# A change to a kernel

A Trainium2 kernel in raw Bass. Each change is traced through the code before it is run; then its result is given, and at the end why.

## The inputs

The reference program's inputs, by name, type and shape:

~~~text
L0_attn_hidden_states: float32 [2, 1024, 1024]
L0_attn_Wqkv: float32 [3072, 1024]
L0_attn_q_ln_w: float32 [1024]
L0_attn_q_ln_b: float32 [1024]
L0_attn_k_ln_w: float32 [1024]
L0_attn_k_ln_b: float32 [1024]
L0_attn_Wout: float32 [1024, 1024]
L0_ffn_weight_real: float32 [1024, 1024]
L0_ffn_bias: float32 [1024]
~~~

## The kernel

This version passes the check below. Parts that the changes do not touch are left out, as marked.

~~~python
from contextlib import ExitStack
import concourse.bass as bass
from concourse import mybir
F32, F16, BF16, U16 = mybir.dt.float32, mybir.dt.float16, mybir.dt.bfloat16, mybir.dt.uint16
ALU = mybir.AluOpType
ACT = mybir.ActivationFunctionType
AX = mybir.AxisListType.X
P = 128
BATCH, SEQ, DM = 2, 1024, 1024
HEADS, DH = 32, 32
TOK = BATCH * SEQ
NT = TOK // P
KT = DM // P
QT = SEQ // P
HALF = 512
# ... lines 16 to 19 left out
VW = 2 * DH + 1
# ... lines 21 to 25 left out
def stored(j):
    return 16 * j + 16
def tile_loop(eng, step):
    step(0, 0, 0, first=True)
    with eng.Fori(0, NT // 2 - 1) as it:
# ... lines 31 to 33 left out
def staggered_loop(eng, step):
    for t in range(2):
        step(t, t, 0, t)
    with eng.Fori(1, NT // 2 - 1) as it:
# ... lines 38 to 41 left out
def build_program(nc, x, wqkv_t, wout_t, wffn_t, ffn_bias, q_w, q_b, k_w, k_b,
                  ident_h, ident_b, mask_nat, mask_tr, q_extra, k_extra, out):
    q_scr = nc.dram_tensor("q_scr", [HEADS, 2 * DH, TOK], F16, kind="Internal").ap()
    k_scr = nc.dram_tensor("k_scr", [HEADS, 2 * DH, TOK], F16, kind="Internal").ap()
    raw_scr = nc.dram_tensor("raw_scr", [NT, P, HEADS, VW], F32, kind="Internal").ap()
    v_scr = nc.dram_tensor("v_scr", [NT, P, HEADS * VW], F16, kind="Internal").ap()
    base_scr = nc.dram_tensor("base_scr", [NT, P, DM], F32, kind="Internal").ap()
    ctx = ExitStack()
    with ctx:
        WORDS = 52864
        arena = ctx.enter_context(nc.sbuf_tensor("arena", [P, WORDS], F32))
        small = ctx.enter_context(nc.sbuf_tensor("small", [P, 288], F32))
        def f32(at, n):
            return arena[:, at:at + n]
        def f16(at, n):
            return arena[:, at:at + n // 2].bitcast(F16)
        at = 0
        idh = f16(at, P); at += P // 2
        idb = arena[:, at:at + P // 2].bitcast(BF16); at += P // 2
        mnat = arena[:, at:at + P // 2].bitcast(BF16); at += P // 2
        mtr = arena[:, at:at + P // 2].bitcast(BF16); at += P // 2
# ... lines 63 to 74 stand in the diff
        xh = [f16(split_at + s * DM, DM) for s in range(2)]
        xl = [f16(split_at + s * DM + DM // 2, DM) for s in range(2)]
        qhl = [f16(split_at + s * DM, 2 * DM).rearrange("p (h s d) -> p h s d", h=HEADS, s=2)
               for s in range(2)]; at += 2 * DM
        turn_at = at
        fb = [f32(turn_at + s * DM, DM) for s in range(2)]
        tbuf = [f16(turn_at + s * DM, 2 * DM).rearrange("p (j t) -> p j t", j=HEADS // 2)
                for s in range(2)]; at += 4 * DM
        vst_at = at
        alpha = f32(vst_at, DM)
        vst = [f16(vst_at + s * HEADS * VW // 2, HEADS * VW).rearrange("p (h c) -> p h c", h=HEADS)
               for s in range(2)]; at += HEADS * VW
        ln_at = at
        ln_w = {"q": f32(at, DM), "k": f32(at + DM, DM)}; at += 2 * DM
        ln_b = {"q": f32(at, DM), "k": f32(at + DM, DM)}; at += 2 * DM
        assert at <= WORDS, at
        XNT_AT, W0_AT, W1_AT = START, START + KT * TOK, START + KT * TOK + KT * DM
        VTILE = HEADS * VW // 2
# ... lines 93 to 103 stand in the diff
        ph = [v.bitcast(BF16)[:, 1:2 * PCOLS:2] for v in p32]
        pl = [f16(v + PCOLS, PCOLS) for v in p_at]
# ... lines 106 to 129 stand in the diff
        var_eps = [small[:, 28 + s:29 + s] for s in range(2)]
        rs = [small[:, 30 + s:31 + s] for s in range(2)]
        nb = [small[:, 32 + s:33 + s] for s in range(2)]
        expo, eps_x, eps_qk, plus_sx, minus_sx = (small[:, c:c + 1] for c in range(44, 49))
        plain = [small[:, 49 + s:50 + s] for s in range(2)]
        minus = [small[:, 51 + s:52 + s] for s in range(2)]
        negm = [small[:, 56 + 8 * s:64 + 8 * s].bitcast(F16) for s in range(2)]
        rrow = [small[:, 72 + P // 2 * s:72 + P // 2 * (s + 1)].bitcast(F16) for s in range(2)]
        recc = [small[:, 200 + HEADS * s:200 + HEADS * (s + 1)] for s in range(2)]
        ps = ctx.enter_context(nc.psum_tensor("ps", [P, 8, HALF], F32))
        def banks(b, n):
            return ps[:, b:b + n, :].rearrange("p b n -> p (b n)")
        def bank16(b):
            return ps[:, b, :].bitcast(F16)
        def sem(name):
            return ctx.enter_context(nc.semaphore(name))
        const_ld = sem("const_ld")
        bc_ld = sem("bc_ld")
        bias_ld = sem("bias_ld")
        wf_ld = [sem(f"wf_ld{j}") for j in range(KT)]
        x_ld = [sem(f"x_ld{s}") for s in range(2)]
# ... lines 151 to 153 left out
        v_st = [sem(f"v_st{s}") for s in range(2)]
        v_ld = [sem(f"v_ld{b}") for b in range(BATCH)]
# ... lines 156 to 159 left out
        raw_ld = [sem(f"raw_ld{s}") for s in range(2)]
        base_ld = [sem(f"base_ld{s}") for s in range(2)]
        out_st = [sem(f"out_st{s}") for s in range(2)]
        setup = sem("setup")
        ones_set = sem("ones_set")
        alpha_set = sem("alpha_set")
        nb_part = sem("nb_part")
        w_hi = sem("w_hi")
# ... lines 168 to 174 stand in the diff
        ve_done = sem("ve_done")
        pow_done = sem("pow_done")
        rstd_done = sem("rstd_done")
        xn_done = sem("xn_done")
        xh_done = sem("xh_done")
        xl_done = sem("xl_done")
        xt_done = sem("xt_done")
        xth_out = sem("xth_out")
        xtl_out = sem("xtl_out")
        mm_done = sem("mm_done")
# ... lines 185 to 199 left out
        plp_done = sem("plp_done")
        plv_done = sem("plv_done")
# ... lines 202 to 215 left out
        w_src = [None, wqkv_t[:, 0:DM], wqkv_t[:, DM:2 * DM], wqkv_t[:, 2 * DM:3 * DM], wout_t]
        F, Q, K, V, WO = range(5)
        LNQ = {Q: "q", K: "k"}
        STEPS = 2 * HEADS
        NAT = [[(0, 0, P, 0), (1, 0, 2 * P, P)], [(2, 0, 3 * P, 0)], [(3, 0, 4 * P, 0)]]
        for i in range(4, QT):
            NAT += [[(i, 0, HALF, 0)], [(i, HALF, P * (i + 1) - HALF, 0)]]
        NB = len(NAT) + 1
        SC = []
        for t in range(QT):
            SC += [(t, max(q0, P * t), q0 + HALF - max(q0, P * t))
                   for q0 in range(P * t // HALF * HALF, SEQ, HALF)]
        NS = len(SC)
        LAST_SC = [max(c for c, x in enumerate(SC) if x[0] == t) for t in range(QT)]
        RB = 3
# ... lines 231 to 236 stand in the diff
            return c if n[1] == 0 else c - 1 + (c >= ROW_AT)
        def row_item(n):
            return NB - 1 if n[1] == STEPS - 1 else NB + ROW_AT - 1
        def step_no(n, per_step=1, more=0):
            return n[0] * (4 * per_step) + (n[1] * per_step + more)
        block = ctx.enter_context(nc.Block())
        @block.sync
        def _(sp):
            def load_x(t, p, j):
                sp.wait_ge(xn_done, slot_free(t))
                sp.dma_start(xc[p], x[bass.ds(t * P, P), :]).then_inc(x_ld[p], 16)
            def load_w(blk, t, p, j):
                sp.wait_ge(w_hi, slot_free(t + NT * (blk - 1)))
                sp.wait_ge(w_lo, slot_free(t + NT * (blk - 1)))
                sp.dma_start(stage[p], w_src[blk][bass.ds(j * P, P), p * HALF:(p + 1) * HALF])\
                  .then_inc(w_ld[p], 16)
            def store_base(t, p):
                sp.wait_ge(mm_out, ready(t))
                sp.dma_start(base_scr[bass.ds(t, 1), :, :].rearrange("o p n -> p (o n)"), fb[p])\
                  .then_inc(base_st[p], 16)
            for t in range(2):
                load_x(t, t, 0)
            for dst, src in ((idh, ident_h), (idb.bitcast(U16), ident_b), (mnat.bitcast(U16), mask_nat),
                             (mtr.bitcast(U16), mask_tr)):
# ... lines 261 to 283 stand in the diff
                        load_w(blk, j * 2 + p, p, j)
            def store_v(t, p):
                sp.wait_ge(vl_done, ready(t))
                sp.dma_start(v_scr[bass.ds(t, 1), :, :].rearrange("o p n -> p (o n)"),
                             vst[p].rearrange("p h c -> p (h c)")).then_inc(v_st[p], 16)
            def load_head(n):
                s, b, h = n[1] % STACKS, n[1] % 2, n[0] * 2 + n[1] // 2
                toks = slice(b * SEQ, (b + 1) * SEQ)
                sp.wait_ge(st_done, step_no(n, NS, NS))
                hq = q_scr[bass.ds(h, 1), :, toks].rearrange("o r t -> (o r) t")
                hk = k_scr[bass.ds(h, 1), :, toks].rearrange("o r t -> (o r) t")
                ex = k_extra[bass.ds(h, 1), :, :].rearrange("o r t -> (o r) t")
# ... lines 296 to 301 left out
            def load_row(n):
                sp.wait_ge(nat_out, step_no(n, NB, ready(row_item(n), RB)))
                sp.dma_start(qs[n[1] % STACKS][0:1, :], rrow[n[1] % 2][0:QT, :])\
                  .then_inc(r_ld[n[1] % 2], 16)
            def store_raw(n, half):
                b, h = n[1] % 2, n[0] * 2 + n[1] // 2
                tile = b * QT + 4 * half
                sp.wait_ge(raw_out, step_no(n, 2, ready(half)))
                sp.dma_start(raw_scr[tile:tile + 4, :, bass.ds(h, 1), :]
                             .rearrange("i p o c -> p i (o c)"),
                             raw[half].rearrange("p (i c) -> p i c", c=VW)).then_inc(raw_st[half], 16)
            def load_v(t, n):
                sp.dma_start(f16(v_at[t], n * HEADS * VW).rearrange("p (t c) -> p t c", t=n),
                             v_scr[t:t + n].rearrange("t p c -> p t c")).then_inc(v_ld[t // QT], 16)
            for t in range(2):
                load_w(WO, t, t, 0)
            for s in range(2):
                sp.wait_ge(t_st[s], stored(NT))
            for s in range(STACKS):
                sp.dma_start(ks[s][0:DH], q_extra).then_inc(extra_ld, 16)
                sp.dma_start(qs[s][0:DH], q_extra).then_inc(extra_ld, 16)
            sp.wait_ge(extra_ld, 16 * 2 * STACKS)
# ... lines 324 to 338 stand in the diff
            for s in range(2):
                sp.wait_ge(v_st[s], stored(NT // 2))
            load_v(QT, 4)
            load_v(QT + 4, 3)
            load_v(NT - 1, 1)
            def four_steps(i):
                for r in range(4):
# ... lines 346 to 349 left out
            with sp.Fori(0, STEPS // 4 - 1) as i:
                four_steps(i)
            for n in range(STEPS - 4, STEPS - 1):
                if n < STEPS - 2:
# ... lines 354 to 356 left out
            def load_tile(t, p):
                sp.wait_ge(osum_done, slot_free(t))
                sp.wait_ge(recc_done, slot_free(t))
                sp.dma_start(rawc[p].rearrange("p h c -> p (h c)"),
                             raw_scr[bass.ds(t, 1), :, :, :].rearrange("o p h c -> p (o h c)"))\
                  .then_inc(raw_ld[p], 16)
            def load_base(t, p):
                sp.wait_ge(c_out, slot_free(t))
                sp.dma_start(basec[p], base_scr[bass.ds(t, 1), :, :].rearrange("o p n -> p (o n)"))\
                  .then_inc(base_ld[p], 16)
                sp.dma_start(xres[p], x[bass.ds(t * P, P), :]).then_inc(base_ld[p], 16)
            def store_out(t, p):
                sp.wait_ge(c_out, ready(t))
                sp.dma_start(out[bass.ds(t * P, P), :], outc[p]).then_inc(out_st[p], 16)
            sp.wait_ge(pv_done, 2 * (STEPS - 1) + 4)
            for half in range(2):
                sp.wait_ge(raw_st[half], stored(STEPS - 1))
            for t in range(2):
                load_tile(t, t)
            sp.dma_start(bias, ffn_bias.partition_broadcast(P)).then_inc(bias_ld, 16)
            for half in range(2):
                store_raw((0, STEPS - 1), half)
            for t in range(2):
                load_base(t, t)
            for half in range(2):
                sp.wait_ge(raw_st[half], stored(STEPS))
            def c_step(t, p, last=False):
                if not last:
# ... lines 385 to 388 left out
            with sp.Fori(1, NT // 2 - 1) as j:
# ... lines 390 to 392 left out
            c_step(NT - 1, 1, last=True)
            for p in range(2):
                store_out(NT - 2 + p, p)
            for p in range(2):
                sp.wait_ge(out_st[p], stored(NT // 2))
        @block.gpsimd
        def _(pool):
# ... lines 400 to 405 left out
            def variance_plus(g, p, eps):
                pool.wait_ge(stats, ready(g))
                nc.gpsimd.tensor_tensor(var_eps[p], mv[p][:, 1:2], eps, ALU.add).then_inc(ve_done, 1)
                pool.wait_ge(ve_done, g + 1)
            def f_step(t, p):
                variance_plus(t, p, eps_x)
                nc.gpsimd.tensor_tensor(plain[p], var_eps[p], expo, ALU.pow).then_inc(pow_done, 1)
                pool.wait_ge(pow_done, t + 1)
                pool.wait_ge(xn_done, slot_free(t))
                nc.gpsimd.tensor_tensor(minus[p], plain[p], minus_sx, ALU.mult)
                nc.gpsimd.tensor_tensor(rs[p], plain[p], plus_sx, ALU.mult).then_inc(nb_part, 1)
                pool.wait_ge(nb_part, t + 1)
# ... lines 418 to 429 stand in the diff
            for blk in (Q, K):
                def qk_step(t, p, j, first=False):
                    g, q = t + NT * blk, t + NT * (blk - 1)
                    variance_plus(g, p, eps_qk)
                    pool.wait_ge(u_done, slot_free(q))
                    nc.gpsimd.tensor_tensor(rs[p], var_eps[p], expo, ALU.pow).then_inc(rstd_done, 1)
                    pool.wait_ge(hi_done, ready(q))
                    nc.gpsimd.tensor_tensor(qhl[p][:, :, 1, :],
                                            u[p].rearrange("p (h d) -> p h d", h=HEADS),
                                            qhl[p][:, :, 0, :], ALU.subtract).then_inc(lo_done, 1)
                tile_loop(pool, qk_step)
            for s in range(2):
                pool.wait_ge(base_st[s], stored(NT // 2))
            for s in range(2):
# ... lines 444 to 458 stand in the diff
                nc.gpsimd.tensor_tensor(basec[p], basec[p], bias, ALU.add).then_inc(resid_done, 1)
            def c_step(t, p, j, first=False):
                pool.wait_ge(osum_done, ready(t))
                pool.wait_ge(recc_done, ready(t))
                o = oc[p].rearrange("p (h d) -> p h d", h=HEADS)
                nc.gpsimd.tensor_tensor(o, o, recc[p].rearrange("p (h o) -> p h o", o=1)
# ... lines 465 to 471 stand in the diff
        def _(act):
            for s in (w_hi, xn_done, xh_done, xth_out, hi_done, qt_out, vh_done, raw_out,
                      oh_done, oth_out):
                act.sem_inc(s, RING)
            act.sem_inc(exp_done, RB)
            for s in (*t_st, *v_st, *raw_st):
                act.sem_inc(s, 16)
            def split_hi(blk, t, p, j):
                act.wait_ge(w_ld[p], j * 16 + (16 * KT * (blk - 1) + 16))
                nc.scalar.activation(wsl[blk % 2][:, bass.ds(j, 1), 0, p * HALF:(p + 1) * HALF]
                                     .rearrange("p o n -> p (o n)"), stage[p], ACT.Copy, scale=SW)\
# ... lines 483 to 489 stand in the diff
                act.wait_ge(x_ld[p], j * 16 + 16)
                act.wait_ge(rstd_done, ready(t))
                act.wait_ge(xl_done, slot_free(t))
                nc.scalar.activation(u[p], xc[p], ACT.Identity, bias=nb[p], scale=rs[p])\
                  .then_inc(xn_done, 1)
                act.wait_ge(xn_done, ready(t))
                act.wait_ge(xt_done, slot_free(t))
# ... lines 497 to 507 stand in the diff
                for p in range(2):
                    xt_high(j * 2 + p - 1, 1 - p)
                    split_hi(Q, j * 2 + p, p, j)
                    normalize_x(j * 2 + p, p, j)
            xt_high(NT - 1, 1)
            def turn_out(scr, q, t, p, stores):
                act.wait_ge(qt_done, ready(q))
                act.wait_ge(t_st[p], stored(stores))
                half = HEADS // 4
                for c in range(2):
                    ins = nc.scalar.activation(
                        tbuf[p][:, c * half:(c + 1) * half, :],
                        bank16(4 + 2 * p + c).rearrange("p (j t) -> p j t", t=P), ACT.Copy)
                ins.then_inc(qt_out, 1)
                act.wait_ge(qt_out, ready(q))
                dst = scr.rearrange("h r t -> (h r) t").rearrange("(j p) t -> p j t", p=P)
                act.dma_start(dst[:, :, bass.ds(t * P, P)], tbuf[p]).then_inc(t_st[p], 16)
            for s in range(2):
                act.wait_ge(base_st[s], stored(NT // 2))
            for blk in (Q, K):
                act.wait_ge(mm_done, NT * blk)
                def qk_step(t, p, j, first=False):
                    q = t + NT * (blk - 1)
                    split_hi(blk + 1, t, p, j)
                    if not first:
                        before = (j if p else j - 1) + NT // 2 * (blk - 1)
                        turn_out({Q: q_scr, K: k_scr}[blk], q - 1, t - 1, 1 - p, before)
# ... lines 535 to 542 left out
            act.wait_ge(mm_done, NT * V)
            act.wait_ge(ones_v, 2)
            def v_step(t, p, j, first=False):
                split_hi(WO, t, p, j)
                if first:
                    turn_out(k_scr, 2 * NT - 1, NT - 1, 1, NT - 1)
                act.wait_ge(mm_out, ready(t + NT * V))
                act.wait_ge(v_st[p], stored(j))
# ... lines 551 to 553 left out
            def exps(n, c):
                p = n[1] % 2
                t, q0, w = SC[c]
                act.wait_ge(st_done, step_no(n, NS, c + 1 + STACKS * NS))
                if c == 0:
                    act.wait_ge(pv_done, step_no(n, 2, 2))
                at = OFF[t] + q0 - P * t
                nc.scalar.activation(p32[p][:, at:at + w], ps[:, SCB[c % RB], q0 % HALF:q0 % HALF + w],
                                     ACT.Exp, scale=SCALE).then_inc(exp_done, 1)
            def raw_copy(n, half):
                act.wait_ge(pv_done, step_no(n, 2, half + 5))
                act.wait_ge(raw_st[half], step_no(n, 16, 16))
                nc.scalar.activation(raw[half], ps[:, PVB[half], 0:4 * VW], ACT.Copy)\
                  .then_inc(raw_out, 1)
            def b_step(n, first=False):
                for c in range(NS):
                    exps(n, c)
                    if c in (6, 11) and not first:
                        raw_copy((n[0], n[1] - 1), c // 11)
            act.wait_ge(mm_done, NT * 4)
            b_step((0, 0), first=True)
            b_step((0, 1))
            with act.Fori(0, STEPS // 4 - 1) as i:
                for r in range(4):
                    b_step((i, 2 + r))
            b_step((0, STEPS - 2))
            b_step((0, STEPS - 1))
            for half in range(2):
                raw_copy((0, STEPS - 1), half)
            def ot_high(t, p):
                act.wait_ge(ott_done, ready(t))
                act.wait_ge(c_done, slot_free(t))
                nc.scalar.activation(ot[p][:, :, 0, :],
                                     bank16(4 + 2 * p).rearrange("p (k t) -> p k t", k=KT),
# ... lines 588 to 597 left out
        def _(dve):
# ... lines 599 to 604 left out
            nc.vector.memset(ones, 1.0).then_inc(ones_set, 1)
            def split_lo(blk, t, p, j):
                dve.wait_ge(w_hi, ready(t + NT * (blk - 1)))
                part = [wsl[blk % 2][:, bass.ds(j, 1), s, p * HALF:(p + 1) * HALF]
# ... lines 609 to 611 left out
            def statistics(g, p, between):
                for c in range(2):
                    ins = nc.vector.bn_stats(bst[p][:, 6 * c:6 * c + 6], xc[p][:, c * HALF:(c + 1) * HALF])
                ins.then_inc(bn_part, 1)
                dve.wait_ge(bn_part, g + 1)
                dve.wait_ge(rstd_done, slot_free(g))
                between()
                nc.vector.bn_aggr(mv[p], bst[p]).then_inc(stats, 1)
            def f_out(t, p, j):
                dve.wait_ge(mm_done, t + 1)
                dve.wait_ge(base_st[p], stored(j))
# ... lines 623 to 629 stand in the diff
                dve.wait_ge(xh_done, ready(t))
                nc.vector.tensor_tensor(xl[p], u[p], xh[p], ALU.subtract).then_inc(xl_done, 1)
            def f_step(t, p, j, last=False):
                xt_low(t - 1, 1 - p)
                if last:
                    split_lo(Q, t, p, j)
                else:
                    dve.wait_ge(x_ld[1 - p], (j + p) * 16 + 16)
                    statistics(t + 1, 1 - p, lambda: split_lo(Q, t, p, j))
                x_low(t, p)
                f_out(t - 2, p, j - 1)
            for t in range(2):
                dve.wait_ge(x_ld[t], 16)
                statistics(t, t, lambda: None)
            for t in range(2):
                x_low(t, t)
            xt_low(0, 0)
            for j in range(KT):
# ... lines 648 to 655 stand in the diff
            nc.vector.tensor_scalar(alpha, banks(2, 2), 1.0 / (DM * SX), None, ALU.mult)\
              .then_inc(alpha_set, 1)
            dve.wait_ge(alpha_set, 1)
            with dve.Fori(1, NT // 2 - 1) as j:
                for p in range(2):
                    f_step(j * 2 + p, p, j)
            f_step(NT - 2, 0, NT // 2 - 1)
            f_step(NT - 1, 1, NT // 2 - 1, last=True)
# ... lines 664 to 666 left out
            def clipped(g, p):
                dve.wait_ge(mm_done, g + 1)
# ... lines 669 to 673 left out
            for blk in (Q, K):
                def qk_step(t, p, j, first=False):
# ... lines 676 to 679 left out
                    statistics(g, p, lambda: split_lo(blk + 1, t, p, j))
# ... lines 681 to 685 left out
                    nc.vector.scalar_tensor_tensor(u[p], u[p], rs[p], b, ALU.mult, ALU.add)\
                      .then_inc(u_done, 1)
                tile_loop(dve, qk_step)
            def maxima(n, c):
                p = n[1] % 2
                dve.wait_ge(nat_done, step_no(n, NB, nat_item(n, c) + 1))
                for i, key, width, col in NAT[c]:
                    at = i if key == 0 else i + 4
                    ins = nc.vector.tensor_reduce(negm[p][:, at:at + 1],
                                                  ps[:, NATB[nat_item(n, c) % RB], col:col + width],
                                                  AX, ALU.max, negate=True)
                ins.then_inc(nat_out, 1)
                if c == len(NAT) - 1:
                    dve.wait_ge(nat_out, step_no(n, NB, ready(nat_item(n, c), RB)))
                    nc.vector.tensor_tensor(negm[p][:, 4:8], negm[p][:, 4:8], negm[p][:, 8:12],
                                            ALU.min).then_inc(negm_done, 1)
            def row_out(n):
                p = n[1] % 2
                dve.wait_ge(nat_done, step_no(n, NB, row_item(n) + 1))
                dve.wait_ge(r_ld[p], n[0] * 32 + stored(n[1] // 2))
                nc.vector.tensor_copy(rrow[p][0:QT, :], bank16(NATB[row_item(n) % RB])[0:QT, 0:P])\
                  .then_inc(nat_out, 1)
            def v_step(t, p, j, edge):
# ... lines 709 to 717 left out
                clipped(t + NT * V, p)
                split_lo(WO, t, p, j)
# ... lines 720 to 723 left out
                  .then_inc(vl_done, 1)
            staggered_loop(dve, v_step)
            def low_part(n, t):
                p = n[1] % 2
                dve.wait_ge(exp_done, step_no(n, NS, ready(LAST_SC[t], RB)))
                cols = slice(OFF[t], OFF[t] + SEQ - P * t)
                nc.vector.tensor_tensor(pl[p][:, cols], p32[p][:, cols], ph[p][:, cols], ALU.subtract)\
                  .then_inc(plv_done, 1)
# ... lines 732 to 745 stand in the diff
                for r in range(4):
# ... lines 747 to 754 stand in the diff
                nc.vector.reciprocal(recc[p], rawc[p][:, :, 2 * DH:VW].rearrange("p h c -> p (h c)"))\
                  .then_inc(recc_done, 1)
                dve.wait_ge(ol_done, slot_free(t))
                nc.vector.tensor_tensor(oc[p].rearrange("p (h d) -> p h d", h=HEADS),
                                        rawc[p][:, :, 0:DH], rawc[p][:, :, DH:2 * DH], ALU.add)\
                  .then_inc(osum_done, 1)
            def c_out_step(t, p, j):
                dve.wait_ge(c_done, ready(t))
                dve.wait_ge(resid_done, ready(t))
                dve.wait_ge(out_st[p], stored(j))
                nc.vector.scalar_tensor_tensor(outc[p], banks(2 * p, 2), 1.0 / (SX * SW), basec[p],
                                               ALU.mult, ALU.add).then_inc(c_out, 1)
            def ot_low(t, p):
                dve.wait_ge(ott_done, ready(t))
                dve.wait_ge(c_done, slot_free(t))
                nc.vector.tensor_copy(ot[p][:, :, 1, :],
                                      bank16(5 + 2 * p).rearrange("p (k t) -> p k t", k=KT))\
# ... lines 772 to 787 left out
        def _(pe):
# ... lines 789 to 793 left out
            def turn_x(t, p):
# ... lines 795 to 797 left out
                for c, part in enumerate((xh[p], xl[p])):
                    for k in range(KT):
                        ins = nc.tensor.transpose(bank16(4 + 2 * p + c)[:, k * P:(k + 1) * P],
                                                  part[:, k * P:(k + 1) * P], idh)
                ins.then_inc(xt_done, 1)
            def product(dst, lhs, wparts, passes, between=None):
                order = [(a, b) for a in range(2) for b in range(2) if (a, b) in passes]
                for k in range(KT):
                    for a, b in order:
                        for c in range(2):
                            ins = nc.tensor.matmul(dst[c], lhs(k, a),
                                                   wparts[:, k, b, c * HALF:(c + 1) * HALF],
                                                   start=(k == 0 and (a, b) == order[0]),
                                                   stop=(k == KT - 1 and (a, b) == order[-1]))
                    if between and k < KT - 1:
                        between(k)
                return ins
            THREE = ((0, 0), (0, 1), (1, 0))
            TWO = ((0, 0), (1, 0))
# ... lines 817 to 823 stand in the diff
                pe.wait_ge(xtl_out, ready(t))
                block_product(F, t, p)
            for t in range(2):
                turn_x(t, t)
# ... lines 828 to 837 stand in the diff
            f_product(1, 1)
            with pe.Fori(1, NT // 2 - 1) as j:
                for p in range(2):
                    turn_x(j * 2 + p + 1, 1 - p)
                    f_product(j * 2 + p, p)
            turn_x(NT - 1, 1)
            f_product(NT - 2, 0)
            f_product(NT - 1, 1)
            def turn_qk(q, p):
                pe.wait_ge(lo_done, ready(q))
                pe.wait_ge(qt_out, slot_free(q))
                for m in range(HEADS // 2):
                    src = qhl[p][:, 2 * m:2 * m + 2, :, :].rearrange("p h s d -> p (h s d)")
                    ins = nc.tensor.transpose(bank16(4 + 2 * p + m // 8)[:, (m % 8) * P:(m % 8 + 1) * P],
                                              src, idh)
                ins.then_inc(qt_done, 1)
            for blk in (Q, K):
                pe.wait_ge(w_lo, ready(NT * blk - 1))
                def step(t, p, j, first=False):
                    block_product(blk, t, p)
                    if blk == K or not first:
                        turn_qk(t + (NT * (blk - 1) - 1), 1 - p)
                tile_loop(pe, step)
            def nat(n, c):
                s = n[1] % STACKS
                pe.wait_ge(nat_out, step_no(n, NB, slot_free(nat_item(n, c))))
                for i, key, width, col in NAT[c]:
                    dst = ps[:, NATB[nat_item(n, c) % RB], col:col + width]
                    diagonal = key + width == P * (i + 1)
                    ins = nc.tensor.matmul(dst, qs[s][:, i * P:(i + 1) * P], ks[s][:, key:key + width],
                                           start=True, stop=not diagonal)
                    if diagonal:
                        ins = nc.tensor.matmul(dst[:, width - P:width], idb, mnat, start=False, stop=True)
                ins.then_inc(nat_done, 1)
            def row(n):
                pe.wait_ge(negm_done, step_no(n) + 1)
                pe.wait_ge(nat_out, step_no(n, NB, slot_free(row_item(n))))
                nc.tensor.transpose(bank16(NATB[row_item(n) % RB])[0:QT, 0:P], negm[n[1] % 2][:, 0:QT], idh)\
# ... lines 876 to 878 left out
            pe.wait_ge(w_lo, ready(NT * V - 1))
            NAT_BESIDE = [[c for c in range(len(NAT)) if c * (KT - 1) // len(NAT) == k]
                          for k in range(KT)]
            def v_step(t, p, j, edge):
                if edge not in (NT - 2, NT - 1):
                    block_product(V, t, p)
# ... lines 885 to 897 left out
                block_product(V, t, p, between)
            staggered_loop(pe, v_step)
            def scores(n, c):
                s = n[1] % STACKS
                t, q0, w = SC[c]
                pe.wait_ge(exp_done, step_no(n, NS, slot_free(c)))
                dst = ps[:, SCB[c % RB], q0 % HALF:q0 % HALF + w]
                diagonal = q0 == P * t
                ins = nc.tensor.matmul(dst, ks[s][:, t * P:(t + 1) * P], qs[s][:, q0:q0 + w],
                                       start=True, stop=not diagonal)
                if diagonal:
                    ins = nc.tensor.matmul(dst[:, 0:P], idb, mtr, start=False, stop=True)
                ins.then_inc(st_done, 1)
# ... lines 911 to 919 stand in the diff
                for t in range(i + 1):
                    at = OFF[t] + P * (i - t)
                    rhs = vtile[b * QT + t][:, bass.ds(h, 1), :].rearrange("p o c -> p (o c)")
                    for part in (ph[p], pl[p]):
                        ins = nc.tensor.matmul(dst, part[:, at:at + P], rhs,
                                               start=(t == 0 and part is ph[p]),
                                               stop=(t == i and part is pl[p]))
                if i % 4 == 3:
                    ins.then_inc(pv_done, 1)
            PV_AFTER = {1: 0, 2: 1, 3: 2, 4: 3, 6: 4, 8: 5, 9: 6, 10: 7}
            def b_step(n, first=False, last=False, final=False):
                nxt, prv = (n[0], n[1] + 2), (n[0], n[1] - 1)
                pe.wait_ge(r_ld[n[1] % 2], n[0] * 32 + stored(n[1] // 2 + 1))
                if not last:
                    head_loaded(nxt)
                for c in range(NS):
                    scores(n, c)
                    if c == ROW_AT and not final:
                        row((n[0], n[1] + 1))
                    if c < len(NAT) and not last:
                        nat(nxt, c)
                    if c in PV_AFTER and not first:
# ... lines 942 to 948 stand in the diff
                for r in range(4):
                    b_step((i, 2 + r))
            b_step((0, STEPS - 2), last=True)
            b_step((0, STEPS - 1), last=True, final=True)
            for i in range(QT):
                with_v((0, STEPS - 1), i)
            def turn_o(t, p):
# ... lines 956 to 958 left out
                for c, part in enumerate((oh[p], ol[p])):
                    for k in range(KT):
                        ins = nc.tensor.transpose(bank16(4 + 2 * p + c)[:, k * P:(k + 1) * P],
                                                  part[:, k * P:(k + 1) * P], idh)
                ins.then_inc(ott_done, 1)
            def out_product(t, p):
# ... lines 965 to 967 left out
                product([ps[:, 2 * p + c, :] for c in range(2)], lambda k, a: ot[p][:, k, a, :],
                        wo, THREE).then_inc(c_done, 1)
            def c_step(t, p, j, edge):
                turn_o(t, p)
                if edge == 1:
                    pe.wait_ge(raw_out, ready(2 * STEPS - 1))
                if edge != 0:
                    out_product(t - 1, 1 - p)
            pe.wait_ge(exp_done, ready(NS * STEPS - 1, RB))
            pe.wait_ge(nat_out, ready(NB * STEPS - 1, RB))
# ... lines 978 to 999 left out
def kernel(**inputs):
# ... lines 1001 to 1005 left out
    arrays = {
        "x": a["L0_attn_hidden_states"].reshape(TOK, DM),
# ... lines 1008 to 1018 left out
    out = nc.dram_tensor("out_dram", (TOK, DM), F32, kind="ExternalOutput").ap()
# ... lines 1020 to 1022 left out
~~~

## The check

Each version is built for the chip and then run in the instruction-level simulator with its race detector on. The run must end, and the outputs must be finite and agree with the reference within bounds. A version can fail by a data race, a semaphore race, a deadlock, NaN or inf, wrong values, a read of memory that it has not written, or a refusal by the build. The simulator fills memory that was never written with NaN and refuses most reads of bytes that still belong to an earlier tile. The race detector takes semaphore waits and drains, with what follows from them, as order. Queue order serves between TensorE's matmuls and transposes, except in the row-tile case below; on another engine it does not order a compute instruction's write after an earlier compute instruction's read, whatever the distance. It also counts as data races, when nothing orders them, two engines on one PSUM bank and 32-partition quadrant, reads included; two matmuls from different row tiles of one tiling mode into one bank and quadrant; and two Pool instructions in which different Q7 cores both read or both write the same 16 partitions, the cores being counted from each operand's start partition. A wait on an engine's compute instruction covers its earlier compute instructions. Most reads of SBUF or PSUM bytes last written under another tensor's name are refused, padding included.

## Change 1, to the kernel above

~~~diff
--- before.py
+++ after.py
@@ -63,12 +63,13 @@
         ones = f32(at, P); at += P
         START = at
         at = START
-        xnt = f16(at, KT * 2 * TOK).rearrange("p (k s t) -> p k s t", k=KT, s=2); at += KT * TOK
+        xnt = f16(at, KT * 2 * TOK).rearrange("p (t k s c) -> p t k s c", t=NT, k=KT, s=2)
+        at += KT * TOK
         wsl = [f16(at + s * KT * DM, KT * 2 * DM).rearrange("p (k s n) -> p k s n", k=KT, s=2)
                for s in range(2)]; at += 2 * KT * DM
         wf = [f32(START + KT * TOK + KT * DM + j * DM, DM) for j in range(KT)]
         stage = [f32(at + s * HALF, HALF) for s in range(2)]; at += 2 * HALF
-        asum = f32(at, DM); at += DM
+        asum = [f32(at + s * DM, DM) for s in range(2)]; at += DM
         xc = [f32(at + s * DM, DM) for s in range(2)]; at += 2 * DM
         u = [f32(at + s * DM, DM) for s in range(2)]; at += 2 * DM
         split_at = at
@@ -93,11 +94,11 @@
         PCOLS = sum(SEQ - P * t for t in range(QT))
         OFF = [sum(SEQ - P * s for s in range(t)) for t in range(QT)]
         PWORDS = PCOLS + PCOLS // 2
-        v_at = [XNT_AT + t * VTILE for t in range(QT)]
-        p_at = [XNT_AT + QT * VTILE, W1_AT]
-        assert p_at[0] + PWORDS <= W0_AT and PWORDS <= KT * DM
+        p_at = [XNT_AT + QT * DM, W1_AT]
         low_at = W1_AT + KT * DM
+        v_at = [XNT_AT + t * VTILE for t in range(QT - 1)] + [ln_at + VTILE]
         v_at += [low_at + t * VTILE for t in range(QT - 1)] + [ln_at]
+        assert (QT - 1) * VTILE <= QT * DM and PWORDS <= QT * DM and PWORDS <= KT * DM
         assert low_at + (QT - 1) * VTILE <= turn_at
         vtile = [f16(v, HEADS * VW).rearrange("p (h c) -> p h c", h=HEADS) for v in v_at]
         p32 = [f32(v, PCOLS) for v in p_at]
@@ -106,24 +107,21 @@
         STACKS = 4
         qs = [f16(turn_at + s * SEQ // 2, SEQ) for s in range(STACKS)]
         ks = [f16(turn_at + (STACKS + s) * SEQ // 2, SEQ) for s in range(STACKS)]
-        raw = [f32(ln_at + VTILE + s * 4 * VW, 4 * VW) for s in range(2)]
-        assert VTILE + 8 * VW <= 4 * DM
+        raw = [f32(ln_at + 2 * VTILE + s * 4 * VW, 4 * VW) for s in range(2)]
+        assert 2 * VTILE + 8 * VW + DM <= 4 * DM
         at = XNT_AT
         rawc = [f32(at + s * HEADS * VW, HEADS * VW).rearrange("p (h c) -> p h c", h=HEADS)
                 for s in range(2)]; at += 2 * HEADS * VW
         oc = [f32(at + s * DM, DM) for s in range(2)]; at += 2 * DM
         oh = [f16(at + s * DM, DM) for s in range(2)]
         ol = [f16(at + s * DM + DM // 2, DM) for s in range(2)]; at += 2 * DM
-        assert at <= p_at[0]
-        at = p_at[0]
         ot = [f16(at + s * DM, 2 * DM).rearrange("p (k s t) -> p k s t", k=KT, s=2) for s in range(2)]
         at += 2 * DM
         basec = [f32(at + s * DM, DM) for s in range(2)]; at += 2 * DM
         outc = [f32(at + s * DM, DM) for s in range(2)]; at += 2 * DM
         assert at <= W0_AT
         xres = [f32(vst_at + s * DM, DM) for s in range(2)]
-        bias = f32(ln_at + VTILE + 8 * VW, DM)
-        assert VTILE + 8 * VW + DM <= 4 * DM
+        bias = f32(ln_at + 2 * VTILE + 8 * VW, DM)
         wo = wsl[0]
         bst = [small[:, 12 * s:12 * s + 12] for s in range(2)]
         mv = [small[:, 24 + 2 * s:26 + 2 * s] for s in range(2)]
@@ -168,7 +166,8 @@
         w_lo = sem("w_lo")
         sign_done = sem("sign_done")
         abs_done = sem("abs_done")
-        asum_done = sem("asum_done")
+        asump_done = sem("asump_done")
+        asumv_done = sem("asumv_done")
         alpha_sum = sem("alpha_sum")
         bn_part = sem("bn_part")
         stats = sem("stats")
@@ -231,6 +230,7 @@
         NATB, SCB, PVB = (4, 5, 6), (7, 0, 1), (2, 3)
         assert NB % RB == 0 and NS % RB == 0
         POOL_T, DVE_T = (0, 1, 2, 4), (3, 5, 6, 7)
+        POOL_END, DVE_END = (0, 3), (1, 2, 4, 5, 6, 7)
         SCALE = float(DH) ** -0.5
         ROW_AT = 5
         def nat_item(n, c):
@@ -261,23 +261,24 @@
                 sp.dma_start(dst, src).then_inc(const_ld, 16)
             for j in range(KT):
                 sp.dma_start(wf[j], wffn_t[j * P:(j + 1) * P, :]).then_inc(wf_ld[j], 16)
-            load_x(2, 0, 1)
+                if j == KT // 2 - 1:
+                    load_x(2, 0, 1)
             for t in range(2):
                 load_w(Q, t, t, 0)
             for dst, src in ((ln_w["q"], q_w), (ln_b["q"], q_b), (ln_w["k"], k_w), (ln_b["k"], k_b)):
                 sp.dma_start(dst, src.partition_broadcast(P)).then_inc(bc_ld, 16)
-            def f_step(t, p, j, last=False):
-                load_w(Q, t, p, j)
-                if not last:
-                    load_x(t + 1, 1 - p, j + p)
-                store_base(t - 2, p)
+            load_w(Q, 2, 0, 1)
+            load_x(3, 1, 1)
             with sp.Fori(1, NT // 2 - 1) as j:
-                for p in range(2):
-                    f_step(j * 2 + p, p, j)
-            f_step(NT - 2, 0, NT // 2 - 1)
-            f_step(NT - 1, 1, NT // 2 - 1, last=True)
-            for p in range(2):
-                store_base(NT - 2 + p, p)
+                load_w(Q, j * 2 + 1, 1, j)
+                load_x(j * 2 + 2, 0, j + 1)
+                store_base(j * 2 - 2, 0)
+                load_w(Q, j * 2 + 2, 0, j + 1)
+                load_x(j * 2 + 3, 1, j + 1)
+                store_base(j * 2 - 1, 1)
+            load_w(Q, NT - 1, 1, NT // 2 - 1)
+            for t in range(NT - 4, NT):
+                store_base(t, t % 2)
             for blk in (K, V):
                 with sp.Fori(0, NT // 2) as j:
                     for p in range(2):
@@ -324,15 +325,22 @@
             for r in range(STACKS):
                 load_head((0, r))
             store_v(0, 0)
-            with sp.Fori(1, NT // 2) as j:
+            with sp.Fori(1, QT // 2 + 1) as j:
+                for p in range(2):
+                    load_w(WO, j * 2 + p, p, j)
+                    store_v(j * 2 + p - 1, 1 - p)
+            sp.wait_ge(mm_done, NT * V + QT)
+            for s in range(2):
+                sp.wait_ge(v_st[s], stored(QT // 2))
+            load_v(0, 4)
+            load_v(4, 3)
+            load_v(QT - 1, 1)
+            with sp.Fori(QT // 2 + 1, NT // 2) as j:
                 for p in range(2):
                     load_w(WO, j * 2 + p, p, j)
                     store_v(j * 2 + p - 1, 1 - p)
             load_row((0, 0))
             store_v(NT - 1, 1)
-            sp.wait_ge(mm_done, NT * 4)
-            load_v(0, 4)
-            load_v(4, 4)
             load_row((0, 1))
             sp.wait_ge(w_lo, ready(NT * 4 - 1))
             sp.wait_ge(vl_done, ready(NT - 1))
@@ -418,12 +426,12 @@
                 nc.gpsimd.tensor_tensor(nb[p], mv[p][:, 0:1], minus[p], ALU.mult).then_inc(rstd_done, 1)
             for t in range(2):
                 f_step(t, t)
-            for j in range(1, KT):
+            for j in range(1, KT // 2):
                 pool.wait_ge(abs_done, j + 1)
                 if j > 1:
-                    pool.wait_ge(asum_done, j - 1)
-                nc.gpsimd.tensor_tensor(asum, wf[0] if j == 1 else asum, wf[j], ALU.add)\
-                  .then_inc(asum_done, 1)
+                    pool.wait_ge(asump_done, j - 1)
+                nc.gpsimd.tensor_tensor(asum[0], wf[0] if j == 1 else asum[0], wf[j], ALU.add)\
+                  .then_inc(asump_done, 1)
             with pool.Fori(1, NT // 2) as i:
                 for p in range(2):
                     f_step(i * 2 + p, p)
@@ -444,15 +452,18 @@
                 nc.gpsimd.memset(vst[s][:, :, 2 * DH:VW], 1.0).then_inc(ones_v, 1)
             def low_parts(n):
                 p = n[1] % 2
-                for t in POOL_T:
+                for t in POOL_END if n[1] >= STEPS - 2 else POOL_T:
                     pool.wait_ge(exp_done, step_no(n, NS, ready(LAST_SC[t], RB)))
                     cols = slice(OFF[t], OFF[t] + SEQ - P * t)
                     nc.gpsimd.tensor_tensor(pl[p][:, cols], p32[p][:, cols], ph[p][:, cols],
                                             ALU.subtract).then_inc(plp_done, 1)
-            with pool.Fori(0, STEPS // 4) as i:
+            with pool.Fori(0, STEPS // 4 - 1) as i:
                 for r in range(4):
                     low_parts((i, r))
+            for n in range(STEPS - 4, STEPS):
+                low_parts((0, n))
             def residual(t, p, j):
+                pool.wait_ge(bias_ld, 16)
                 pool.wait_ge(base_ld[p], j * 32 + 32)
                 nc.gpsimd.tensor_tensor(basec[p], basec[p], xres[p], ALU.add).then_inc(xres_done, 1)
                 pool.wait_ge(xres_done, t + 1)
@@ -465,7 +476,6 @@
                                         .broadcast_to([P, HEADS, DH]), ALU.mult).then_inc(o_done, 1)
                 if not first:
                     residual(t - 1, 1 - p, j if p else j - 1)
-            pool.wait_ge(bias_ld, 16)
             tile_loop(pool, c_step)
             residual(NT - 1, 1, NT // 2 - 1)
         @block.scalar
@@ -483,7 +493,7 @@
                   .then_inc(w_hi, 1)
             def xt_high(t, p):
                 act.wait_ge(xt_done, ready(t))
-                nc.scalar.activation(xnt[:, :, 0, bass.ds(t * P, P)],
+                nc.scalar.activation(xnt[:, bass.ds(t, 1), :, 0, :].rearrange("p o k c -> p (o k) c"),
                                      bank16(4 + 2 * p).rearrange("p (k t) -> p k t", k=KT), ACT.Copy)\
                   .then_inc(xth_out, 1)
             def normalize_x(t, p, j):
@@ -497,11 +507,12 @@
                 nc.scalar.activation(xh[p], u[p], ACT.Copy).then_inc(xh_done, 1)
             for t in range(2):
                 normalize_x(t, t, 0)
-            xt_high(0, 0)
             for j in range(KT):
                 act.wait_ge(wf_ld[j], 16)
                 nc.scalar.activation(wsl[F][:, j, 0, :], wf[j], ACT.Sign).then_inc(sign_done, 1)
-            act.wait_ge(asum_done, KT - 1)
+            xt_high(0, 0)
+            act.wait_ge(asump_done, KT // 2 - 1)
+            act.wait_ge(asumv_done, KT // 2 - 1)
             for t in range(2):
                 split_hi(Q, t, t, 0)
             with act.Fori(1, NT // 2) as j:
@@ -623,7 +634,7 @@
                 nc.vector.tensor_tensor(fb[p], banks(2 * p, 2), alpha, ALU.mult).then_inc(mm_out, 1)
             def xt_low(t, p):
                 dve.wait_ge(xt_done, ready(t))
-                nc.vector.tensor_copy(xnt[:, :, 1, bass.ds(t * P, P)],
+                nc.vector.tensor_copy(xnt[:, bass.ds(t, 1), :, 1, :].rearrange("p o k c -> p (o k) c"),
                                       bank16(5 + 2 * p).rearrange("p (k t) -> p k t", k=KT))\
                   .then_inc(xtl_out, 1)
             def x_low(t, p):
@@ -648,8 +659,15 @@
                 dve.wait_ge(sign_done, j + 1)
                 nc.vector.scalar_tensor_tensor(wf[j], wf[j], -1.0, wf[j], ALU.mult, ALU.max)\
                   .then_inc(abs_done, 1)
-            dve.wait_ge(x_ld[0], 32)
-            statistics(2, 0, lambda: None)
+                if j == KT // 2:
+                    dve.wait_ge(x_ld[0], 32)
+                    statistics(2, 0, lambda: None)
+            for j in range(KT // 2 + 1, KT):
+                dve.wait_ge(abs_done, j + 1)
+                if j > KT // 2 + 1:
+                    dve.wait_ge(asumv_done, j - KT // 2 - 1)
+                nc.vector.tensor_tensor(asum[1], wf[KT // 2] if j == KT // 2 + 1 else asum[1], wf[j],
+                                        ALU.add).then_inc(asumv_done, 1)
             for t in range(2):
                 split_lo(Q, t, t, 0)
             dve.wait_ge(alpha_sum, 1)
@@ -732,14 +750,17 @@
             LOW_BEFORE = {5: 5, 6: 6, 7: 7}
             def b_step(n, first=False, last=False, final=False):
                 for c in range(len(NAT)):
-                    if c in LOW_BEFORE and not first:
+                    if c in LOW_BEFORE and not first and not final:
                         low_part((n[0], n[1] - 1), LOW_BEFORE[c])
                     if c == ROW_AT and not final:
                         row_out((n[0], n[1] + 1))
                     if not last:
                         maxima((n[0], n[1] + 2), c)
-                    if c == 9:
+                    if c == 9 and not last:
                         low_part(n, DVE_T[0])
+                if last:
+                    for t in DVE_END:
+                        low_part(n, t)
             b_step((0, 0), first=True)
             b_step((0, 1))
             with dve.Fori(0, STEPS // 4 - 1) as i:
@@ -747,8 +768,6 @@
                     b_step((i, 2 + r))
             b_step((0, STEPS - 2), last=True)
             b_step((0, STEPS - 1), last=True, final=True)
-            for t in DVE_T[1:]:
-                low_part((0, STEPS - 1), t)
             def sums(t, p, j):
                 dve.wait_ge(raw_ld[p], j * 16 + 16)
                 dve.wait_ge(o_done, slot_free(t))
@@ -817,7 +836,7 @@
             def block_product(blk, t, p, between=None):
                 pe.wait_ge(mm_out, slot_free(t + NT * blk))
                 product([ps[:, 2 * p + c, :] for c in range(2)],
-                        lambda k, a: xnt[:, k, a, bass.ds(t * P, P)],
+                        lambda k, a: xnt[:, bass.ds(t, 1), k, a, :].rearrange("p o c -> p (o c)"),
                         wsl[blk % 2], TWO if blk == F else THREE, between).then_inc(mm_done, 1)
             def f_product(t, p):
                 pe.wait_ge(xth_out, ready(t))
@@ -828,10 +847,12 @@
             pe.wait_ge(sign_done, KT)
             f_product(0, 0)
             pe.wait_ge(ones_set, 1)
-            pe.wait_ge(asum_done, KT - 1)
+            pe.wait_ge(asump_done, KT // 2 - 1)
+            pe.wait_ge(asumv_done, KT // 2 - 1)
             for c in range(2):
-                ins = nc.tensor.matmul(ps[:, 2 + c, :], ones, asum[:, c * HALF:(c + 1) * HALF],
-                                       start=True, stop=True)
+                for s in range(2):
+                    ins = nc.tensor.matmul(ps[:, 2 + c, :], ones, asum[s][:, c * HALF:(c + 1) * HALF],
+                                           start=(s == 0), stop=(s == 1))
             ins.then_inc(alpha_sum, 1)
             turn_x(2, 0)
             pe.wait_ge(alpha_set, 1)
@@ -911,9 +932,13 @@
             def with_v(n, i):
                 p, b, h = n[1] % 2, n[1] % 2, n[0] * 2 + n[1] // 2
                 half = i // 4
-                for low_done, tiles in ((plp_done, POOL_T), (plv_done, DVE_T)):
+                end = n[1] >= STEPS - 2
+                for low_done, tiles in (((plp_done, POOL_END), (plv_done, DVE_END)) if end else
+                                        ((plp_done, POOL_T), (plv_done, DVE_T))):
                     if i in tiles:
-                        pe.wait_ge(low_done, step_no(n, 4, tiles.index(i) + 1))
+                        before = n[1] - (STEPS - 2) if end else 0
+                        pe.wait_ge(low_done, step_no((n[0], n[1] - before), 4,
+                                                     before * len(tiles) + tiles.index(i) + 1))
                 if i % 4 == 0:
                     pe.wait_ge(raw_out, step_no(n, 2, slot_free(half)))
                 dst = ps[:, PVB[half], (i % 4) * VW:(i % 4 + 1) * VW]
@@ -942,7 +967,7 @@
                         with_v(prv, PV_AFTER[c])
             pe.wait_ge(mm_out, ready(NT * 4 - 1))
             b_step((0, 0), first=True)
-            pe.wait_ge(v_ld[0], 16 * 2)
+            pe.wait_ge(v_ld[0], 16 * 3)
             b_step((0, 1))
             pe.wait_ge(v_ld[1], 16 * 3)
             with pe.Fori(0, STEPS // 4 - 1) as i:
~~~

### Trace

1. The diff, in order.
   - xnt becomes tile-major.
   - asum becomes two buffers, with `at += DM` unchanged.
   - p_at[0], v_at[7], raw, bias, ot, basec and outc move.
   - asum_done splits into asump_done (Pool) and asumv_done (DVE).
   - POOL_END and DVE_END are new.
   - SP reorders the F-phase loads and stores, and loads batch 0 of V halfway through the V phase.
   - Pool sums wf[0..3], its low parts get a peeled tail, and the bias_ld wait moves into residual.
   - ACT moves xt_high(0) after the signs and waits on two sum semaphores.
   - DVE takes statistics(2) at j == 4, then sums wf[4..7]; its low parts of the last two steps change.
   - PE gets new xnt indexing, four alpha matmuls, new low-part waits and v_ld[0] at 48.

2. xnt. One tile takes 8 * 2 * 128 = 2048 f16, which is 1024 words, so 16 tiles take 16384 = KT * TOK. Writers use `xnt[:, bass.ds(t, 1), :, 0, :]` (ACT) and `..., 1, :]` (DVE); PE reads `xnt[:, bass.ds(t, 1), k, a, :]`. Both halves of the split are written before the product. The lhs is 128 columns of step 1. This closes.

3. Attention space. VTILE is 1040, so v tiles 0 to 6 end at word 7280 of XNT, below 8192. PCOLS is 4608 and PWORDS 6912, so p_at[0] ends at 15104, below 16384. v_at[7] takes ln_at+1040 to 2080, raw 2080 to 2600, bias 2600 to 3624 of 4096. These are disjoint.

4. The early load_v. Does xnt still have readers? `sp.wait_ge(mm_done, NT * V + QT)` is 56, so V product 7 is done, and tiles 0 to 7 fill exactly words 0 to 8191. Does v_st mislead? Stores 0 to 8 have been issued. v_st[0] at 80 means stores 0, 2, 4 and 6. Store 8 could add to it, but vst[0] is rewritten for tile 8 only after ACT's `act.wait_ge(v_st[p], stored(j))` with j = 4, also 80, so 80 is reached before store 8 is issued. v_st[1] at 80 has exactly stores 1, 3, 5 and 7. Three DMAs give v_ld[0] 48, which PE awaits. The ln region under v_at[7] is read last in the DVE's K steps, which precede the V-phase vl_done that SP has awaited. This closes.

5. Low-part counts. Steps 0 to 61 give 4 * 62 = 248 on each semaphore. For step 62, `before` is 0, and PE waits for 249 and 250 on Pool, 249 to 254 on DVE. For step 63, `before` is 1: 248 + 2 + 1, and 248 + 6 + 1 up to 260. DVE's b_step 62 first finishes tiles 5, 6 and 7 of step 61, then runs six; the final step runs six. All counts agree, and POOL_END with DVE_END covers tiles 0 to 7.

6. C phase. rawc ends at 4160, oc 6208, oh/ol 8256, ot 10304, basec 12352, outc 14400. ol[1] overlaps p32[0] by 64 words, but load_tile and everything after it follow pv_done 130, which is step 62, the last user of p = 0. Step 63 uses p_at[1] and batch-1 V tiles elsewhere. The bias wait still precedes the read of bias.

7. SP's F loop. j runs 1 to 6: weights 3 to 14, x 4 to 15, stores 0 to 11; the tail does weight 15 and stores 12 to 15. Each load's wait refers to an earlier tile, and store_base(0) needs f_out(0), which needs x tile 3, loaded before the loop. No cycle appears.

8. The asum buffers. `asum = [f32(at + s * DM, DM) for s in range(2)]; at += DM` then `xc = [f32(at + s * DM, DM) ...]`. With A the start, asum[0] is A to A+1023, asum[1] is A+1024 to A+2047, and xc[0] starts at A+1024. So asum[1] is exactly xc[0]. Is xc[0] dead while asum[1] lives?
   - `load_x(2, 0, 1)` fills xc[0] with x tile 2. DVE awaits x_ld[0] at 32 and runs statistics(2, 0), whose bn_part wait closes its own reads.
   - DVE then writes asum[1] = wf[4] + wf[5] over it, and adds wf[6] and wf[7].
   - ACT awaits asumv_done 3, then in the loop with j = 1, p = 0 runs normalize_x(2), reading `xc[p]`. That read is ordered after the sum, so it takes the absolute-weight sums in place of x tile 2: certain wrong data for tokens 256 to 383.

9. Who overwrites asum[1] while PE needs it? The next load is `load_x(j * 2 + 2, 0, j + 1)` with j = 1, x tile 4 into xc[0]. Its wait is `xn_done, slot_free(4)`, met by normalize_x(2). PE's alpha matmuls read `asum[s]` after f_product(0, 0). Does anything make load_x(4) wait for them?
   - normalize_x(2) waits for x_ld, rstd_done of tile 2 and xl_done of tile 0. rstd_done comes from Pool, fed by statistics(2); xl_done from DVE's x_low(0). None is behind alpha.
   - ACT's earlier xt_high(1, 0) waits xt_done of tile 1; PE issues turn_x(1, 1) in the loop before f_product(0, 0).
   - split_hi(Q, 2) waits on w_ld, whose DMA waits w_hi and w_lo of item 0. SP's load_w(Q, 3) waits for item 1. DVE issues both split_lo calls before `dve.wait_ge(alpha_sum, 1)`.
   
   No path carries alpha_sum or alpha_set to the load. PE's read of asum[1] and the DMA's write of the same 1024 words are unordered. The Trainium skill says engines run in parallel and are joined only by semaphores, so nothing implicit closes this.

10. Remaining places. The alpha matmuls use start on s = 0 and stop on s = 1 within each of banks 2 and 3, one group per bank, accumulating properly. wf is overwritten by split_hi only after both sum semaphores. These close.

11. Weighing. The overlap gives two faults: tile 2 is normalized from sums (certain, finite, seen only at the final comparison), and load_x(4) writes under PE's alpha matmuls with no ordering, which the race detector meets during the run whatever the timing. The second is expected first: a data race between the DMA into xc[0] and the PE read of asum[1], with wrong values behind it.

Verdict before the run: it fails with a data race (chance of passing: 3 in 100).

### Result

The version failed with a data race.

~~~text
RaceCondition: Single-core race (core 0)
WRITE(arena) without proper synchronization with prior op READ(arena) which is PE instruction #66, but this WRITE is only synchronized with PE instructions through #32. The current op is SDMA packets on HWDGE queue of SP (qSPDynamicHW) engines 0,1,2,3,4,5,6,7,8,9,10,11,12,13,14,15 (#24 on engine 0).
Prior Instruction I-3024 :  PE Matmult out=[dt.float32@ps_set+1024:[[4096, 128], [1, 512]]] in=[dt.float32@arena_set+35200:[[52864, 128], [1, 512]], dt.float32@arena_set+256:[[52864, 128], [1, 128]]] start_tensor_calc=False stop_tensor_calc=True tile_size=(128, 128) tile_position=(0, 0) 
Current Instruction I-114 :  SP DMACopy out=[dt.float32@arena_set+35200:[[52864, 128], [1, 1024]], R64[SP_bcreg0_lo:SP_bcreg0_hi]] in=[dt.float32@in_x_set:R[SP_tmp_112][[1024, 128], [1, 1024]], R64[SP_bcreg0_lo:SP_bcreg0_hi]] queue=qSPDynamicHW mode=Copy oob_is_err=True cce_op=AluOpType.bypass single_packet=False ant_dge_precooked=True  update:S[x_ld0]+=16
~~~

## Trying a fix

Steps 8 and 9 found this. `arena_set+35200` is both `asum[1]`, read by PE #66, the last alpha matmul, and `xc[0]`, written by I-114 with 1024 words of x. A repair can advance `at` by both `asum` buffers; a wait alone would leave tile 2 overwritten.

~~~diff
--- before.py
+++ after.py
@@ -70,5 +70,5 @@
         wf = [f32(START + KT * TOK + KT * DM + j * DM, DM) for j in range(KT)]
         stage = [f32(at + s * HALF, HALF) for s in range(2)]; at += 2 * HALF
-        asum = [f32(at + s * DM, DM) for s in range(2)]; at += DM
+        asum = [f32(at + s * DM, DM) for s in range(2)]; at += 2 * DM
         xc = [f32(at + s * DM, DM) for s in range(2)]; at += 2 * DM
         u = [f32(at + s * DM, DM) for s in range(2)]; at += 2 * DM
~~~

`asum[1]` keeps 35200 to 36223 and `xc[0]` starts at 36224, so both the race and the lost x tile 2 go. The arena ends at 51616 + 1024 = 52640, within 52864, and `low_at` stays fixed while `turn_at` rises to 42368, so the V tiles still fit. The counts of the V phase and the last two steps agree on recount. What remains is a second fault that this early stop hid, in later phases that have not run. Chance of passing: 89 in 100.

The patched version passed the check.

The run confirms the single-line patch in the simulator, though the patched version was not run on a chip. It cures the fault: `asum[1]` and `xc[0]` no longer share words, and no wait is added. It gives up 1024 spare arena words and leaves 224. The cause's "PE #66, the last alpha matmul" is false: after 32 transposes and 32 product matmuls it is the second of four, c = 0 and s = 1.

## Why change 1 failed

The deciding rule, from the check and the Trainium skill, is that a DMA comes after another engine's read only by semaphore waits and drains, with what follows from them. In the original kernel one `asum` fitted its DM words, so no x load wrote the words of the alpha matmuls. A chip would be harmed: the load can replace sums PE is reading, and tile 2 is lost on any schedule.

The trace in hindsight. The forecast was right, by the true cause. Step 8 found the overlap and step 9 the missing order, and the message confirms both. One detail is false: step 9's "ACT's earlier xt_high(1, 0)". With j = 1, p = 0 the call `xt_high(j * 2 + p - 1, 1 - p)` is `xt_high(1, 1)`; the conclusion stands. Step 9's "w_hi and w_lo of item 0" rests on the left-out `slot_free`, and step 4's account of the ln region rests on left-out K-step lines. Step 8's fault, tile 2 normalized from the sums, was not run to a comparison; the patched version does not have it, since `xc[0]` now starts after `asum[1]` ends.

To carry over. When one buffer in a hand-laid arena becomes a list of two, check that the running offset grows by both sizes; if not, find which tensor starts inside the second, and whether the contents of each are dead, with waits that prove it, before the other is written.
